# First full kernel: per-request LoRA residual folded into a language-routed top-2 MoE-LoRA linear layer, with split float32r products and a seven-trip batch loop

A Trainium2 kernel in raw Bass, reviewed for correctness before it was run.

## The reference

~~~python
import numpy as np
import jax
import jax.numpy as jnp
def _softmax(x, axis=-1):
    return jax.nn.softmax(x, axis=axis)
def _gelu(x):
    return jax.nn.gelu(x, approximate=True)
def _silu(x):
    return jax.nn.silu(x)
def _sigmoid(x):
    return jax.nn.sigmoid(x)
def _layernorm(x, axis=-1, eps=1e-05):
    m = jnp.mean(x, axis=axis, keepdims=True)
    v = jnp.var(x, axis=axis, keepdims=True)
    return (x - m) / jnp.sqrt(v + eps)
def _scatter_add(tgt, idx, src, axis=0):
    return tgt.at[idx].add(src)
def _segment_sum(src, seg, n):
    return jax.ops.segment_sum(src, seg, n)
kernel_name = 'mk_cond_resid_d2_seqx_r2_091e92'
def setup_inputs(seed: int=0):
    np.random.seed(seed)
    _w = jnp.asarray
    def _rec_inputs():
        import jax
        import jax.numpy as jnp
        _rk = jax.random.key(seed)
        x = -7.109e-05 + 0.9999 * jax.random.normal(jax.random.fold_in(_rk, 1), (8, 512, 2048), jnp.float32)
        _lenS = 512 - jax.random.randint(jax.random.fold_in(_rk, 7), (8,), 0, max(1, 512 // 4) + 1, jnp.int32)
        _lenS2 = 512 - jax.random.randint(jax.random.fold_in(_rk, 8), (8,), 0, max(1, 512 // 4) + 1, jnp.int32)
        itok_B_4_50 = jax.random.randint(jax.random.fold_in(_rk, 11), (8,), 4, 51, jnp.int32)
        itok_B_0_7 = jax.random.randint(jax.random.fold_in(_rk, 12), (8,), 0, 8, jnp.int32)
        return (x, itok_B_4_50, itok_B_0_7)
    x, itok_B_4_50, itok_B_0_7 = _rec_inputs()
    def _L0_cond_setup():
        import jax, jax.numpy as jnp
        import numpy as np
        RANK = 16
        ALPHA = 16.0
        SCALING = ALPHA / RANK
        key = jax.random.key(seed)
        k1, k2, k3, k4 = jax.random.split(key, 4)
        batch, n_tok, d_in, d_out, n_adapters, rank = (8, 1024, 2048, 2048, 64, RANK)
        x = jax.random.normal(k1, (batch, n_tok, d_in), dtype=jnp.float32)
        A = jax.random.normal(k2, (n_adapters, d_out, rank), dtype=jnp.float32) * 0.02
        B = jax.random.normal(k3, (n_adapters, rank, d_in), dtype=jnp.float32)
        adapter_ids = jax.random.randint(k4, (batch,), 0, n_adapters, dtype=jnp.int32)
        return {'x': x, 'A': A, 'B': B, 'adapter_ids': adapter_ids}
    _L0_cond_all = _L0_cond_setup()
    _L0_cond_in = {k: v for k, v in _L0_cond_all.items() if k in ('A', 'B')}
    del _L0_cond_all
    def _L1_cond_setup():
        import jax, jax.numpy as jnp
        import numpy as np
        TOP_K = 2
        LANG_BIAS = 5.0
        SCALING = 32.0 / 16.0
        LANGUAGE_PAD_ID = -1
        key = jax.random.key(seed)
        ks = jax.random.split(key, 6)
        B, T, D, O, E, R = (4, 1024, 2048, 2048, 8, 16)
        x = jax.random.normal(ks[0], (B, T, D), dtype=jnp.float32)
        language_ids = jax.random.randint(ks[1], (B,), 0, E).astype(jnp.int64)
        W = jax.random.normal(ks[2], (O, D), dtype=jnp.float32) * (1.0 / np.sqrt(D))
        Wr = jax.random.normal(ks[3], (E, D), dtype=jnp.float32) * (1.0 / np.sqrt(D))
        A = jax.random.normal(ks[4], (E, R, D), dtype=jnp.float32) * (1.0 / np.sqrt(D))
        Bm = jax.random.normal(ks[5], (O, R), dtype=jnp.float32) * 0.0
        Bm = jnp.broadcast_to(Bm, (E, O, R)) + jax.random.normal(ks[5], (E, O, R), dtype=jnp.float32) * 0.02
        return {'x': x, 'language_ids': language_ids, 'W': W, 'Wr': Wr, 'A': A, 'B': Bm}
    _L1_cond_all = _L1_cond_setup()
    _L1_cond_in = {k: v for k, v in _L1_cond_all.items() if k in ('W', 'Wr', 'A', 'B')}
    del _L1_cond_all
    return {'x': x, 'itok_B_4_50': itok_B_4_50, 'itok_B_0_7': itok_B_0_7, 'L0_cond_A': _L0_cond_in['A'], 'L0_cond_B': _L0_cond_in['B'], 'L1_cond_W': _L1_cond_in['W'], 'L1_cond_Wr': _L1_cond_in['Wr'], 'L1_cond_A': _L1_cond_in['A'], 'L1_cond_B': _L1_cond_in['B']}
def reference(x, itok_B_4_50, itok_B_0_7, L0_cond_A, L0_cond_B, L1_cond_W, L1_cond_Wr, L1_cond_A, L1_cond_B):
    import jax
    import jax.numpy as jnp
    def _L0_cond_ref(x, A, B, adapter_ids):
        import jax, jax.numpy as jnp
        import numpy as np
        RANK = 16
        ALPHA = 16.0
        SCALING = ALPHA / RANK
        B_req = B[adapter_ids]
        A_req = A[adapter_ids]
        Bx = jnp.einsum('bni,bri->bnr', x, B_req)
        out = jnp.einsum('bnr,bor->bno', Bx, A_req)
        return out * SCALING
    def _L1_cond_ref(x, language_ids, W, Wr, A, B):
        import jax, jax.numpy as jnp
        import numpy as np
        TOP_K = 2
        LANG_BIAS = 5.0
        SCALING = 32.0 / 16.0
        LANGUAGE_PAD_ID = -1
        base = jnp.einsum('btd,od->bto', x, W)
        E = Wr.shape[0]
        logits = jnp.einsum('btd,ed->bte', x.astype(jnp.float32), Wr.astype(jnp.float32))
        expert_targets = language_ids
        valid = expert_targets >= 0
        tgt = jnp.where(valid, expert_targets, 0)
        bias = jax.nn.one_hot(tgt, E, dtype=logits.dtype) * LANG_BIAS
        bias = jnp.where(valid[:, None], bias, 0.0)
        logits = logits + bias[:, None, :]
        topw, topi = jax.lax.top_k(logits, TOP_K)
        weights = jax.nn.softmax(topw, axis=-1)
        gates = jnp.sum(jax.nn.one_hot(topi, E, dtype=weights.dtype) * weights[..., None], axis=-2)
        gates = gates.astype(x.dtype)
        h = jnp.einsum('btd,erd->bter', x, A)
        lora_out = jnp.einsum('bter,bte,eor->bto', h, gates, B)
        return base + SCALING * lora_out
    x = x + _L0_cond_ref(x, L0_cond_A, L0_cond_B, itok_B_4_50)
    x = x + _L1_cond_ref(x, itok_B_0_7, L1_cond_W, L1_cond_Wr, L1_cond_A, L1_cond_B)
    return x
_drawn_inputs = setup_inputs
def setup_inputs(seed=0):
    import zlib
    import numpy as np
    out = dict(_drawn_inputs(seed))
    spreads = {}
    factors = {}
    for name, (base, spread) in spreads.items():
        noise = np.random.default_rng([zlib.crc32(name.encode()), seed]).standard_normal(out[name].shape)
        drawn = base * np.exp(spread * noise) if base else spread * noise
        out[name] = jnp.asarray(drawn.astype(out[name].dtype))
    for name, factor in factors.items():
        out[name] = (out[name] * factor).astype(out[name].dtype)
    return out
~~~

## The kernel

A first version; none has passed the check yet.

The kernel computes both residual layers in one pass over x. It adds the identity to W, transposes it once into a DRAM scratch, and forms G = A0ᵀ(W+I)ᵀ for all eight requests, so the first adapter becomes a rank-16 correction to the main product. For the main product and G, every fp32 operand is split into a rounded float32r high part and a remainder, and three products give close to fp32 accuracy. A software pipeline over batches streams W pieces through a ring of four. Routing, gating and the next batch's transposes run inside the main product's time.

~~~python
import concourse.bass as bass
from concourse import mybir
from contextlib import ExitStack
class Count:
    def __init__(self, sem, per, start=0, step=1):
        self.sem, self.per, self.start, self.step = sem, per, start, step
    def after(self, batch, n):
        return (batch * self.per + (self.start + n)) * self.step
def adapted_moe_lora_kernel(nc, x, adapter_ids, language_ids, A0, B0, W, Wr, A, Bm, out):
    f32, f32r, i32, u32 = mybir.dt.float32, mybir.dt.float32r, mybir.dt.int32, mybir.dt.uint32
    ALU = mybir.AluOpType
    ACT = mybir.ActivationFunctionType
    P = 128
    NB, T, D = x.shape
    NAD, _, R = A0.shape
    E = Wr.shape[0]
    LANG_BIAS, SCALING = 5.0, 2.0
    KT = D // P
    TT = T // P
    CW = 512
    NC = D // CW
    OJ = CW // P
    ER = E * R
    NAUX = ER + E
    AW = NAUX + R
    PPC = KT + 1
    PIECES = NC * PPC
    RING = 4
    AHEAD = RING - 1
    PAIRS = NC * KT // 2
    WBUF = 4
    XQ = 4
    NXQ = KT // XQ
    assert NB * R == P and ER == P and PIECES % RING == 0 and PAIRS % WBUF == 0 and TT == OJ == 4
    wt_scr = nc.dram_tensor("wt_scr", (NC, KT // 2, P, 2, CW), f32, kind="Internal").ap()
    g_scr = nc.dram_tensor("g_scr", (2, P, D + NAUX), f32, kind="Internal").ap()
    ctx = ExitStack()
    with ctx:
        def sem(name):
            return ctx.enter_context(nc.semaphore(name))
        def sb(name, shape, dt, c=ctx):
            return c.enter_context(nc.sbuf_tensor(name, shape, dt))
        ident = sb("ident", [P, P], f32)
        iota = sb("iota", [P, E], f32)
        bias = sb("bias", [P, NB, E], f32)
        awb = sb("awb", [P, KT, 2, AW], f32r)
        b0t = sb("b0t", [P, KT, P], f32)
        bt = sb("bt", [P, D], f32)
        s1 = ExitStack()
        with s1:
            NW = 3
            HK = KT // 2
            NG = 4
            an = sb("an", [P, D], f32, s1)
            wrn = sb("wrn", [E, D], f32, s1)
            b0n = sb("b0n", [P, D], f32, s1)
            bn = sb("bn", [P, E, KT, R], f32, s1)
            bnj = sb("bnj", [P, KT, ER], f32, s1)
            a0n = sb("a0n", [P, KT, P], f32, s1)
            a0h = sb("a0h", [P, KT, P], f32r, s1)
            a0l = sb("a0l", [P, KT, P], f32r, s1)
            wn = [sb(f"wn{i}", [P, OJ, HK * P], f32, s1) for i in range(NW)]
            wst = sb("wst", [P, 2 * NG, CW], f32, s1)
            gwh = sb("gwh", [P, NG, CW], f32r, s1)
            gwl = sb("gwl", [P, NG, CW], f32r, s1)
            gs = sb("gs", [P, 2, CW], f32r, s1)
            gx = sb("gx", [P, NAUX], f32, s1)
            gx2 = sb("gx2", [P, NAUX], f32, s1)
            ids = sb("ids", [1, NB], i32, s1)
            lid = sb("lid", [P, NB], i32, s1)
            lidf = sb("lidf", [P, NB], f32, s1)
            ioi = sb("ioi", [P, E], i32, s1)
            tp = [s1.enter_context(nc.psum_tensor(f"tp{i}", [P, CW], f32)) for i in range(2)]
            xp = [s1.enter_context(nc.psum_tensor(f"xp{i}", [P, CW], f32)) for i in range(2)]
            gp = [s1.enter_context(nc.psum_tensor(f"gp{i}", [P, CW], f32)) for i in range(2)]
            gxp = s1.enter_context(nc.psum_tensor("gxp", [P, 2, AW], f32))
            d_ids, d_lid, d_a, d_b0, d_bn, d_a0 = (sem(n) for n in ("d_ids", "d_lid", "d_a", "d_b0", "d_bn", "d_a0"))
            d_w = [sem(f"d_w{i}") for i in range(NW)]
            d_ws = [sem(f"d_ws{i}") for i in range(NG)]
            d_g = sem("d_g")
            c_pool, c_diag, c_tp, c_st, c_gh, c_gl, c_gm = (
                sem(n) for n in ("c_pool", "c_diag", "c_tp", "c_st", "c_gh", "c_gl", "c_gm"))
            c_xp, c_xd, c_bp, c_ba, c_a0, c_b0, c_g, c_ga, c_gd, c_lang = (
                sem(n) for n in ("c_xp", "c_xd", "c_bp", "c_ba", "c_a0", "c_b0", "c_g", "c_ga", "c_gd",
                                 "c_lang"))
            a_v = A.rearrange("e r d -> (e r) d")
            w_v = W.rearrange("(c j p) (h n) -> c h p j n", c=NC, p=P, h=2)
            NP = NC * KT
            LAG = 2
            def on_diagonal(i):
                return OJ * (i // 2) // HK == i % 2
            def split_g_hi(e, c):
                e.wait_ge(c_gm, KT * (c + 1))
                e.wait_ge(d_g, 32 * c)
                e.copy(gs[:, 0, :], gp[c % 2][:, :]).then_inc(c_ga, 1)
            def split_g_lo(e, c):
                e.wait_ge(c_ga, c + 1)
                e.tensor_tensor(out=gs[:, 1, :], in0=gp[c % 2][:, :], in1=gs[:, 0, :].bitcast(f32),
                                op=ALU.subtract).then_inc(c_gd, 1)
            with nc.Block() as block:
                @block.gpsimd
                def _(e):
                    e.memset(ident[:, :], 0.0).then_inc(c_pool, 1)
                    e.iota(ioi[:, :], pattern=[[1, E]], base=0, channel_multiplier=0).then_inc(c_pool, 1)
                    e.wait_ge(c_pool, 2)
                    e.affine_select(out=ident[:, :], in_=ident[:, :], compare_op=ALU.not_equal, fill=1.0, base=0,
                                    pattern=[[-1, P]], channel_multiplier=1).then_inc(c_pool, 1)
                    e.tensor_copy(iota[:, :], ioi[:, :]).then_inc(c_pool, 1)
                    e.wait_ge(d_bn, 16)
                    for m in range(E):
                        e.tensor_copy(bnj[:, :, m * R:(m + 1) * R], bn[:, m, :, :]).then_inc(c_pool, 1)
                @block.sync
                def _(e):
                    e.dma_start(an[:, :], a_v).then_inc(d_a, 16)
                    e.dma_start(wrn[:, :], Wr).then_inc(d_a, 16)
                    def load_w(i):
                        c, h = divmod(i, 2)
                        e.dma_start(wn[i % NW][:, :, :], w_v[c, h]).then_inc(d_w[i % NW], 16)
                    for i in range(NW):
                        load_w(i)
                    for n in range(0, NP, 2):
                        if n % HK == 0 and n and n // HK - 1 + NW < 2 * NC:
                            e.wait_ge(c_tp, n)
                            load_w(n // HK - 1 + NW)
                        e.wait_ge(c_st, n + 2)
                        e.dma_start(wt_scr[n // KT, n % KT // 2], wst[:, n % (2 * NG):n % (2 * NG) + 2, :])\
                         .then_inc(d_ws[n // 2 % NG], 16)
                        if n % KT == 2 and n > KT:
                            c = n // KT - 1
                            e.wait_ge(c_gd, c + 1)
                            for s in range(2):
                                e.dma_start(g_scr[s, :, c * CW:(c + 1) * CW], gs[:, s, :].bitcast(f32)).then_inc(d_g, 16)
                    e.wait_ge(c_gd, NC)
                    for s in range(2):
                        e.dma_start(g_scr[s, :, D - CW:D], gs[:, s, :].bitcast(f32)).then_inc(d_g, 16)
                    e.wait_ge(c_gd, NC + 2)
                    for s in range(2):
                        e.dma_start(g_scr[s, :, D:D + NAUX], gs[:, s, 0:NAUX].bitcast(f32)).then_inc(d_g, 16)
                    e.wait_ge(d_g, 32 * (NC + 1))
                    for i in range(NG):
                        e.wait_ge(d_ws[i], 16 * (NP // 2 // NG))
                @block.scalar
                def _(e):
                    e.dma_start(ids[:, :], adapter_ids.rearrange("(a n) -> a n", a=1)).then_inc(d_ids, 16)
                    e.dma_start(lid[:, :], language_ids.rearrange("(a n) -> a n", a=1).to_broadcast([P, NB]))\
                     .then_inc(d_lid, 16)
                    e.dma_start(bn[:, :, :, :], Bm.rearrange("e (p j) r -> p e j r", p=P)).then_inc(d_bn, 16)
                    e.wait_ge(d_ids, 16)
                    for b in range(NB):
                        a = e.value_load(ids[0:1, b:b + 1], min_val=0, max_val=NAD - 1)
                        e.dma_start(b0n[b * R:(b + 1) * R, :], B0[bass.ds(a, 1), :, :].rearrange("a r d -> (a r) d"))\
                         .then_inc(d_b0, 16)
                        e.dma_start(a0n[:, :, b * R:(b + 1) * R],
                                    A0[bass.ds(a, 1), :, :].rearrange("a (k p) r -> p (a k) r", p=P))\
                         .then_inc(d_a0, 16)
                    for k in range(KT):
                        e.wait_ge(c_xp, k + 1)
                        e.copy(awb[:, k, 0, 0:NAUX], xp[k % 2][:, 0:NAUX])
                        e.copy(b0t[:, k, :], xp[k % 2][:, NAUX:NAUX + P]).then_inc(c_b0, 1)
                    bt_v = bt[:, :].rearrange("c (p j) -> c j p", j=KT)
                    for q in range(KT // 4):
                        e.wait_ge(c_bp, q + 1)
                        e.copy(bt_v[:, 4 * q:4 * q + 4, :],
                               xp[q % 2][:, :].rearrange("c (j p) -> c j p", j=4)).then_inc(c_ba, 1)
                    e.wait_ge(c_b0, KT)
                    e.copy(awb[:, :, 0, NAUX:AW], b0t[:, :, 0:R]).then_inc(c_b0, 1)
                    e.wait_ge(d_a0, 16 * NB)
                    e.copy(a0h[:, :, :], a0n[:, :, :]).then_inc(c_a0, 1)
                    for n in range(NP):
                        e.wait_ge(c_tp, n + 1)
                        if n >= 2 * NG:
                            e.wait_ge(d_ws[n // 2 % NG], 16 * (n // 2 // NG))
                        e.copy(wst[:, n % (2 * NG), :], tp[n % 2][:, :]).then_inc(c_st, 1)
                        if n % KT == LAG and n > KT:
                            split_g_hi(e, n // KT - 1)
                    split_g_hi(e, NC - 1)
                    e.wait_ge(c_g, 1)
                    e.copy(gx[:, :], gxp[:, 1, 0:NAUX]).then_inc(c_ga, 1)
                    e.wait_ge(c_gd, NC + 1)
                    e.wait_ge(d_g, 32 * NC)
                    e.copy(gs[:, 0, 0:NAUX], gx2[:, :]).then_inc(c_ga, 1)
                @block.vector
                def _(e):
                    e.wait_ge(c_pool, 4)
                    e.wait_ge(d_lid, 16)
                    e.tensor_copy(lidf[:, :], lid[:, :]).then_inc(c_lang, 1)
                    e.wait_ge(c_lang, 1)
                    e.tensor_tensor(out=bias[:, :, :], in0=iota[:, :].unsqueeze(1).to_broadcast([P, NB, E]),
                                    in1=lidf[:, :].unsqueeze(2).to_broadcast([P, NB, E]), op=ALU.is_equal)\
                     .then_inc(c_lang, 1)
                    e.wait_ge(c_lang, 2)
                    e.tensor_scalar(bias[:, :, :], bias[:, :, :], LANG_BIAS, None, ALU.mult).then_inc(c_lang, 1)
                    for k in range(KT):
                        e.wait_ge(c_b0, k + 1)
                        e.tensor_tensor(out=awb[:, k, 1, 0:NAUX], in0=xp[k % 2][:, 0:NAUX],
                                        in1=awb[:, k, 0, 0:NAUX].bitcast(f32), op=ALU.subtract).then_inc(c_xd, 1)
                    e.wait_ge(c_b0, KT + 1)
                    e.tensor_tensor(out=awb[:, :, 1, NAUX:AW], in0=b0t[:, :, 0:R],
                                    in1=awb[:, :, 0, NAUX:AW].bitcast(f32), op=ALU.subtract).then_inc(c_xd, 1)
                    e.wait_ge(c_a0, 1)
                    e.tensor_tensor(out=a0l[:, :, :], in0=a0n[:, :, :], in1=a0h[:, :, :].bitcast(f32),
                                    op=ALU.subtract).then_inc(c_a0, 1)
                    def add_identity(i):
                        if not on_diagonal(i):
                            return
                        c, h = divmod(i, 2)
                        e.wait_ge(d_w[i % NW], 16 * (i // NW + 1))
                        for j in range(OJ):
                            at = (OJ * c + j) * P - h * HK * P
                            if at >= 0:
                                e.tensor_tensor(out=wn[i % NW][:, j, at:at + P], in0=wn[i % NW][:, j, at:at + P],
                                                in1=ident[:, :], op=ALU.add).then_inc(c_diag, 1)
                    add_identity(0)
                    for n in range(NP):
                        if n % HK == HK // 2 and n // HK + 1 < 2 * NC:
                            add_identity(n // HK + 1)
                        e.wait_ge(c_st, n + 1)
                        if n >= NG:
                            e.wait_ge(c_gm, n - NG + 1)
                        e.tensor_copy(gwh[:, n % NG, :], wst[:, n % (2 * NG), :]).then_inc(c_gh, 1)
                        e.wait_ge(c_gh, n + 1)
                        e.tensor_tensor(out=gwl[:, n % NG, :], in0=wst[:, n % (2 * NG), :],
                                        in1=gwh[:, n % NG, :].bitcast(f32), op=ALU.subtract).then_inc(c_gl, 1)
                        if n % KT == LAG and n > KT:
                            split_g_lo(e, n // KT - 1)
                    split_g_lo(e, NC - 1)
                    e.wait_ge(c_ga, NC + 1)
                    e.tensor_tensor(out=gx2[:, :], in0=gxp[:, 0, 0:NAUX], in1=gx[:, :], op=ALU.add)\
                     .then_inc(c_gd, 1)
                    e.wait_ge(c_ga, NC + 2)
                    e.tensor_tensor(out=gs[:, 1, 0:NAUX], in0=gx2[:, :], in1=gs[:, 0, 0:NAUX].bitcast(f32),
                                    op=ALU.subtract).then_inc(c_gd, 1)
                @block.tensor
                def _(e):
                    e.wait_ge(c_pool, 3)
                    e.wait_ge(d_a, 32)
                    e.wait_ge(d_b0, 16 * NB)
                    for k in range(KT):
                        if k >= 2:
                            e.wait_ge(c_xd, k - 1)
                        cols = slice(k * P, (k + 1) * P)
                        e.transpose(xp[k % 2][:, 0:ER], an[:, cols], ident[:, :])
                        e.transpose(xp[k % 2][:, ER:NAUX], wrn[:, cols], ident[0:E, 0:E])
                        e.transpose(xp[k % 2][:, NAUX:NAUX + P], b0n[:, cols], ident[:, :]).then_inc(c_xp, 1)
                    e.wait_ge(c_xd, KT)
                    e.wait_ge(c_pool, 4 + E)
                    for q in range(KT // 4):
                        if q >= 2:
                            e.wait_ge(c_ba, q - 1)
                        for j in range(4):
                            last = e.transpose(xp[q % 2][:, j * P:(j + 1) * P], bnj[:, 4 * q + j, :], ident[:, :])
                        last.then_inc(c_bp, 1)
                    def products_of_g(n):
                        c, k = divmod(n, KT)
                        if n == 0:
                            e.wait_ge(c_a0, 2)
                        if k == 0 and c >= 2:
                            e.wait_ge(c_gd, c - 1)
                        e.wait_ge(c_gl, n + 1)
                        s = n % NG
                        e.matmul(gp[c % 2][:, :], a0h[:, k, :], gwh[:, s, :], start=k == 0, stop=False)
                        e.matmul(gp[c % 2][:, :], a0h[:, k, :], gwl[:, s, :], start=False, stop=False)
                        last = e.matmul(gp[c % 2][:, :], a0l[:, k, :], gwh[:, s, :], start=False, stop=k == KT - 1)
                        return last
                    for n in range(NP + LAG):
                        if n < NP:
                            i = n // HK
                            if n % HK == 0:
                                e.wait_ge(d_w[i % NW], 16 * (i // NW + 1))
                                e.wait_ge(c_diag, OJ * sum(on_diagonal(m) for m in range(i + 1)))
                            if n >= 2:
                                e.wait_ge(c_st, n - 1)
                            for j in range(OJ):
                                at = n % HK * P
                                last = e.transpose(tp[n % 2][:, j * P:(j + 1) * P], wn[i % NW][:, j, at:at + P],
                                                   ident[:, :])
                            last.then_inc(c_tp, 1)
                        if n >= LAG:
                            products_of_g(n - LAG).then_inc(c_gm, 1)
                    e.wait_ge(c_xd, KT + 1)
                    for k in range(KT):
                        for s, w in enumerate((a0h, a0l)):
                            last = e.matmul(gxp[:, :, :], w[:, k, :], awb[:, k, :, :], start=k + s == 0,
                                            stop=k == KT - 1 and s == 1)
                    last.then_inc(c_g, 1)
        xh = sb("xh", [P, KT, T], f32r)
        xl = sb("xl", [P, KT, T], f32r)
        xst = [sb(f"xst{i}", [P, TT, XQ * P], f32) for i in range(2)]
        w32 = [sb(f"w32_{i}", [P, 2, CW], f32) for i in range(WBUF)]
        wh = sb("wh", [P, RING, CW], f32r)
        wl = sb("wl", [P, RING, CW], f32r)
        g48 = sb("g48", [P, D + NAUX], f32r)
        st48 = sb("st48", [P, TT, P], f32)
        bxt = sb("bxt", [P, T], f32r)
        aux = sb("aux", [P, TT, AW], f32)
        auxl = sb("auxl", [P, TT, AW], f32)
        lg = sb("lg", [P, TT, E], f32)
        mx = sb("mx", [P, TT, E], f32)
        ix = sb("ix", [P, TT, E], u32)
        ixf = sb("ixf", [P, TT, 2], f32)
        df = sb("df", [P, TT], f32)
        ex = sb("ex", [P, TT], f32)
        den = sb("den", [P, TT], f32)
        rec = sb("rec", [P, TT], f32)
        wt2 = sb("wt2", [P, TT, 2], f32)
        oh = sb("oh", [P, TT, 2, E], f32)
        ohw = sb("ohw", [P, TT, 2, E], f32)
        gate = sb("gate", [P, TT, E], f32)
        hg = sb("hg", [P, TT, ER], f32)
        hgh = sb("hgh", [P, T], f32r)
        hgl = sb("hgl", [P, T], f32r)
        ost = [sb(f"ost{t}", [P, CW], f32) for t in range(TT)]
        acc = [ctx.enter_context(nc.psum_tensor(f"acc{t}", [P, CW], f32)) for t in range(TT)]
        pa = ctx.enter_context(nc.psum_tensor("pa", [P, TT, CW], f32))
        XB = (2, 3)
        s_w = [sem(f"s_w{i}") for i in range(WBUF)]
        s_x = [sem(f"s_x{i}") for i in range(2)]
        s_o = [sem(f"s_o{t}") for t in range(TT)]
        s_g = sem("s_g")
        s_z = sem("s_z")
        w_in = [Count(s, PAIRS // WBUF, step=16) for s in s_w]
        x_in = [Count(s, NXQ // 2, step=16) for s in s_x]
        o_out = [Count(s, NC, step=16) for s in s_o]
        g_in = Count(s_g, 3, step=16)
        made_hi = Count(sem("s_wh"), PIECES)
        made_lo = Count(sem("s_wl"), PIECES)
        used = Count(sem("s_pe"), PIECES, AHEAD)
        summed = Count(sem("s_acc"), NC * TT)
        ev_act = Count(sem("s_eva"), NC * TT // 2, 1)
        ev_dve = Count(sem("s_evd"), NC * TT // 2, 1)
        x_tp = Count(sem("s_tp"), KT)
        x_hi = Count(sem("s_xh"), KT)
        x_lo = Count(sem("s_xl"), KT)
        aux_pe = Count(sem("s_aux"), 4)
        aux_act = Count(sem("s_axa"), 6)
        aux_dve = Count(sem("s_axd"), 13 + 2 * TT)
        b0_act = Count(sem("s_b0a"), 1)
        b0_dve = Count(sem("s_b0d"), 1)
        def chunk_tile(c, t):
            return TT // 2 * c + t // 2 + 1
        class Steps:
            def __init__(self):
                self.queues = {n: [] for n in ("pe", "act", "dve", "sp")}
            def add(self, engine, step, *args):
                self.queues[engine].append((step, args))
            def run(self, engine, e, b):
                for step, args in self.queues[engine]:
                    step(e, b, *args)
        def first(b):
            return isinstance(b, int) and b == 0
        def x_load(e, b, q):
            if q >= 2 or not first(b):
                e.wait_ge(x_tp.sem, x_tp.after(b, (q - 1) * XQ))
            e.dma_start(xst[q % 2][:, :, :],
                        x[bass.ds(b, 1), :, q * XQ * P:(q + 1) * XQ * P].rearrange("a (t p) n -> p (a t) n", p=P))\
             .then_inc(x_in[q % 2].sem, 16)
        def x_transpose(e, b, k):
            q = k // XQ
            if k % XQ == 0:
                e.wait_ge(x_in[q % 2].sem, x_in[q % 2].after(b, q // 2 + 1))
            if k >= 2 or not first(b):
                e.wait_ge(x_lo.sem, x_lo.after(b, k - 1))
            for t in range(TT):
                last = e.transpose(pa[:, XB[k % 2], t * P:(t + 1) * P], xst[q % 2][:, t, k % XQ * P:(k % XQ + 1) * P],
                                   ident[:, :])
            last.then_inc(x_tp.sem, 1)
        def x_split_hi(e, b, k):
            e.wait_ge(x_tp.sem, x_tp.after(b, k + 1))
            e.copy(xh[:, k, :], pa[:, XB[k % 2], :]).then_inc(x_hi.sem, 1)
        def x_split_lo(e, b, k):
            e.wait_ge(x_hi.sem, x_hi.after(b, k + 1))
            e.tensor_tensor(out=xl[:, k, :], in0=pa[:, XB[k % 2], :], in1=xh[:, k, :].bitcast(f32),
                            op=ALU.subtract).then_inc(x_lo.sem, 1)
        def x_block(s, k, shift):
            for engine, step in (("pe", x_transpose), ("act", x_split_hi), ("dve", x_split_lo)):
                s.add(engine, lambda e, b, k, step=step: step(e, b + shift, k), k)
        def w_load(e, b, n):
            c, kk = divmod(n % PAIRS, KT // 2)
            gone = n - WBUF
            pieces = gone // (KT // 2) * PPC + gone % (KT // 2) * 2 + 2
            if gone >= 0:
                e.wait_ge(made_lo.sem, made_lo.after(b, pieces))
            e.dma_start(w32[n % WBUF][:, :, :], wt_scr[c, kk]).then_inc(w_in[n % WBUF].sem, 16)
        def w_source(c, k):
            return bt[:, c * CW:(c + 1) * CW] if k == KT else w32[k // 2 % WBUF][:, k % 2, :]
        def w_split_hi(e, b, c, k):
            i = c * PPC + k
            if k < KT and k % 2 == 0:
                n = c * KT // 2 + k // 2
                e.wait_ge(w_in[n % WBUF].sem, w_in[n % WBUF].after(b, n // WBUF + 1))
            e.wait_ge(used.sem, used.after(b, i + 1 - RING))
            e.copy(wh[:, i % RING, :], w_source(c, k)).then_inc(made_hi.sem, 1)
        def w_split_lo(e, b, c, k):
            i = c * PPC + k
            e.wait_ge(made_hi.sem, made_hi.after(b, i + 1))
            e.tensor_tensor(out=wl[:, i % RING, :], in0=w_source(c, k), in1=wh[:, i % RING, :].bitcast(f32),
                            op=ALU.subtract).then_inc(made_lo.sem, 1)
        def three_products(e, o, h, l, s, start):
            e.matmul(o, h, wh[:, s, :], start=start, stop=False)
            e.matmul(o, h, wl[:, s, :], start=False, stop=False)
            return e.matmul(o, l, wh[:, s, :], start=False, stop=False)
        def products(e, b, c, k):
            i = c * PPC + k
            e.wait_ge(made_lo.sem, made_lo.after(b, i + 1))
            if k == KT and c == 0:
                e.wait_ge(aux_dve.sem, aux_dve.after(b, aux_dve.per))
            for t in range(TT):
                toks = slice(t * P, (t + 1) * P)
                if k == 0:
                    ev = (ev_dve, ev_act)[t % 2]
                    e.wait_ge(ev.sem, ev.after(b, chunk_tile(c - 1, t)))
                if k < KT:
                    last = three_products(e, acc[t][:, :], xh[:, k, toks], xl[:, k, toks], i % RING, k == 0)
                else:
                    last = three_products(e, acc[t][:, :], hgh[:, toks], hgl[:, toks], i % RING, False)
                if t == TT - 1:
                    last.then_inc(used.sem, 1)
                if k == KT:
                    e.matmul(acc[t][:, :], bxt[:, toks], g48[:, c * CW:(c + 1) * CW], start=False, stop=True)\
                     .then_inc(summed.sem, 1)
        def evacuate(e, b, c, t):
            e.wait_ge(summed.sem, summed.after(b, c * TT + t + 1))
            e.wait_ge(o_out[t].sem, o_out[t].after(b, c))
            if t % 2:
                e.copy(ost[t][:, :], acc[t][:, :]).then_inc(ev_act.sem, 1)
            else:
                e.tensor_copy(ost[t][:, :], acc[t][:, :]).then_inc(ev_dve.sem, 1)
        def store(e, b, c, t):
            ev = (ev_dve, ev_act)[t % 2]
            e.wait_ge(ev.sem, ev.after(b, chunk_tile(c, t)))
            e.dma_start(out[bass.ds(b, 1), t * P:(t + 1) * P, c * CW:(c + 1) * CW].rearrange("a p n -> p (a n)"),
                        ost[t][:, :]).then_inc(o_out[t].sem, 16)
        def g_load(e, b):
            e.wait_ge(summed.sem, summed.after(b, 0))
            for row, part in ((0, 0), (R, 0), (2 * R, 1)):
                e.dma_start(g48[row:row + R, :].bitcast(f32), g_scr[part, bass.ds(b * R, R), :]).then_inc(s_g, 16)
        def aux_sums(e, b):
            e.wait_ge(b0_dve.sem, b0_dve.after(b, 0))
            for t in range(TT):
                toks = slice(t * P, (t + 1) * P)
                for k in range(KT):
                    if t == 0:
                        e.wait_ge(x_lo.sem, x_lo.after(b, k + 1))
                    for s, w in enumerate((xh, xl)):
                        last = e.matmul(pa[:, t, 0:2 * AW], w[:, k, toks], awb[:, k, :, :].rearrange("p s n -> p (s n)"),
                                        start=k + s == 0, stop=k == KT - 1 and s == 1)
            last.then_inc(aux_pe.sem, 1)
        def wait_aux(e, b, pe=0, act=0, dve=0):
            for count, n in ((aux_pe, pe), (aux_act, act), (aux_dve, dve)):
                if n:
                    e.wait_ge(count.sem, count.after(b, n))
        def act_1(e, b):
            wait_aux(e, b, pe=1)
            e.copy(auxl[:, :, :], pa[:, :, AW:2 * AW]).then_inc(aux_act.sem, 1)
        def dve_1(e, b):
            wait_aux(e, b, act=1)
            e.tensor_tensor(out=aux[:, :, :], in0=pa[:, :, 0:AW], in1=auxl[:, :, :], op=ALU.add)\
             .then_inc(aux_dve.sem, 1)
        def act_2(e, b):
            wait_aux(e, b, dve=1)
            e.copy(st48[:, :, 0:R].bitcast(f32r), aux[:, :, NAUX:AW]).then_inc(aux_act.sem, 1)
            e.copy(st48[:, :, 2 * R:3 * R].bitcast(f32r), aux[:, :, NAUX:AW]).then_inc(aux_act.sem, 1)
        def dve_2(e, b):
            wait_aux(e, b, act=2)
            e.tensor_tensor(out=st48[:, :, R:2 * R], in0=aux[:, :, NAUX:AW], in1=st48[:, :, 0:R], op=ALU.subtract)\
             .then_inc(aux_dve.sem, 1)
        def pe_2(e, b):
            wait_aux(e, b, act=3, dve=2)
            for t in range(TT):
                last = e.transpose(pa[:, 0, t * P:(t + 1) * P], st48[:, t, :], ident[:, :])
            last.then_inc(aux_pe.sem, 1)
        def act_3(e, b):
            wait_aux(e, b, pe=2)
            e.copy(bxt[:, :], pa[:, 0, :]).then_inc(aux_act.sem, 1)
        def pe_3(e, b):
            wait_aux(e, b, act=4)
            e.wait_ge(s_g, g_in.after(b, 3))
            for t in range(TT):
                last = e.matmul(pa[:, t, 0:NAUX], bxt[:, t * P:(t + 1) * P], g48[:, D:D + NAUX], start=True, stop=True)
            last.then_inc(aux_pe.sem, 1)
        def dve_3(e, b):
            wait_aux(e, b, pe=3)
            e.tensor_tensor(out=aux[:, :, 0:NAUX], in0=aux[:, :, 0:NAUX], in1=pa[:, :, 0:NAUX], op=ALU.add)\
             .then_inc(aux_dve.sem, 1)
            wait_aux(e, b, dve=3)
            e.tensor_tensor(out=lg[:, :, :], in0=aux[:, :, ER:NAUX],
                            in1=bias[:, bass.ds(b, 1), :].to_broadcast([P, TT, E]), op=ALU.add)\
             .then_inc(aux_dve.sem, 1)
            wait_aux(e, b, dve=4)
            e.sem_inc(s_z, 1)
            for t in range(TT):
                e.max(mx[:, t, :], lg[:, t, :]).then_inc(aux_dve.sem, 1)
            wait_aux(e, b, dve=4 + TT)
            e.tensor_tensor(out=df[:, :], in0=mx[:, :, 1], in1=mx[:, :, 0], op=ALU.subtract).then_inc(aux_dve.sem, 1)
            for t in range(TT):
                e.max_index(ix[:, t, :], mx[:, t, :], lg[:, t, :]).then_inc(aux_dve.sem, 1)
        N3 = 5 + 2 * TT
        def act_4(e, b):
            wait_aux(e, b, dve=5 + TT)
            e.activation(ex[:, :], df[:, :], ACT.Exp).then_inc(aux_act.sem, 1)
        def dve_4(e, b):
            wait_aux(e, b, dve=N3)
            e.tensor_copy(ixf[:, :, :], ix[:, :, 0:2]).then_inc(aux_dve.sem, 1)
            wait_aux(e, b, act=5)
            e.tensor_scalar(den[:, :], ex[:, :], 1.0 / SCALING, 1.0 / SCALING, ALU.mult, ALU.add)\
             .then_inc(aux_dve.sem, 1)
            wait_aux(e, b, dve=N3 + 1)
            e.tensor_tensor(out=oh[:, :, :, :],
                            in0=iota[:, :].unsqueeze(1).unsqueeze(1).to_broadcast([P, TT, 2, E]),
                            in1=ixf[:, :, :].unsqueeze(3).to_broadcast([P, TT, 2, E]), op=ALU.is_equal)\
             .then_inc(aux_dve.sem, 1)
            wait_aux(e, b, dve=N3 + 2)
            e.reciprocal(wt2[:, :, 0], den[:, :]).then_inc(aux_dve.sem, 1)
            wait_aux(e, b, dve=N3 + 4)
            e.tensor_tensor(out=wt2[:, :, 1], in0=wt2[:, :, 0], in1=ex[:, :], op=ALU.mult).then_inc(aux_dve.sem, 1)
            wait_aux(e, b, dve=N3 + 5)
            e.tensor_tensor(out=ohw[:, :, :, :], in0=oh[:, :, :, :],
                            in1=wt2[:, :, :].unsqueeze(3).to_broadcast([P, TT, 2, E]), op=ALU.mult)\
             .then_inc(aux_dve.sem, 1)
        def dve_5(e, b):
            wait_aux(e, b, dve=N3 + 6)
            e.tensor_tensor(out=gate[:, :, :], in0=ohw[:, :, 0, :], in1=ohw[:, :, 1, :], op=ALU.add)\
             .then_inc(aux_dve.sem, 1)
            wait_aux(e, b, dve=N3 + 7)
            for t in range(TT):
                last = e.tensor_tensor(out=hg[:, t, :].rearrange("p (e r) -> p e r", e=E),
                                       in0=aux[:, t, 0:ER].rearrange("p (e r) -> p e r", e=E),
                                       in1=gate[:, t, :].unsqueeze(2).to_broadcast([P, E, R]), op=ALU.mult)
                last.then_inc(aux_dve.sem, 1)
        N5 = N3 + 7 + TT
        def pe_4(e, b):
            wait_aux(e, b, dve=N5)
            for t in range(TT):
                last = e.transpose(pa[:, 0, t * P:(t + 1) * P], hg[:, t, :], ident[:, :])
            last.then_inc(aux_pe.sem, 1)
        def act_5(e, b):
            wait_aux(e, b, pe=4)
            e.copy(hgh[:, :], pa[:, 0, :]).then_inc(aux_act.sem, 1)
        def dve_6(e, b):
            wait_aux(e, b, act=6)
            e.tensor_tensor(out=hgl[:, :], in0=pa[:, 0, :], in1=hgh[:, :].bitcast(f32), op=ALU.subtract)\
             .then_inc(aux_dve.sem, 1)
        aux_dve.per = N5 + 1
        def next_b0_hi(e, b):
            wait_aux(e, b, pe=1)
            e.copy(awb[:, :, 0, NAUX:AW], b0t[:, :, bass.ds((b + 1) * R, R)]).then_inc(b0_act.sem, 1)
        def next_b0_lo(e, b):
            e.wait_ge(b0_act.sem, b0_act.after(b, 1))
            e.tensor_tensor(out=awb[:, :, 1, NAUX:AW], in0=b0t[:, :, bass.ds((b + 1) * R, R)],
                            in1=awb[:, :, 0, NAUX:AW].bitcast(f32), op=ALU.subtract).then_inc(b0_dve.sem, 1)
        AUX_AT = {1: (("pe", pe_2), ("act", act_3)),
                  3: (("pe", pe_3), ("dve", dve_3)),
                  5: (("act", act_4), ("dve", dve_4)),
                  7: (("dve", dve_5),),
                  9: (("pe", pe_4), ("act", act_5), ("dve", dve_6))}
        def batch(more):
            s = Steps()
            pieces = [(c, k) for c in range(NC) for k in range(PPC)]
            def split(i):
                if i < PIECES:
                    s.add("act", w_split_hi, *pieces[i])
                    s.add("dve", w_split_lo, *pieces[i])
                    c, k = pieces[i]
                    n = c * KT // 2 + k // 2
                    if k < KT and k % 2 and (more or n + WBUF < PAIRS):
                        s.add("sp", w_load, n + WBUF)
            for i in range(AHEAD):
                split(i)
            s.add("pe", aux_sums)
            for engine, step in (("act", act_1), ("dve", dve_1), ("act", act_2), ("dve", dve_2)):
                s.add(engine, step)
            for i, (c, k) in enumerate(pieces):
                split(i + AHEAD)
                s.add("pe", products, c, k)
                if c == 0:
                    for engine, step in AUX_AT.get(k, ()):
                        s.add(engine, step)
                if more and c == 1 and k == 0:
                    s.add("act", next_b0_hi)
                    s.add("dve", next_b0_lo)
                    for q in range(2):
                        s.add("act", lambda e, b, q: x_load(e, b + 1, q), q)
                if more and c == NC - 1 and k < KT:
                    x_block(s, k, 1)
                    if k % XQ == XQ - 1 and k // XQ + 2 < NXQ:
                        s.add("act", lambda e, b, q: x_load(e, b + 1, q), k // XQ + 2)
                if k == KT:
                    for t in range(TT):
                        s.add(("dve", "act")[t % 2], evacuate, c, t)
                    for t in range(TT):
                        s.add("sp", store, c, t)
            if more:
                s.add("sp", lambda e, b: g_load(e, b + 1))
            return s
        start = Steps()
        for n in range(WBUF):
            start.add("sp", lambda e, b, n: w_load(e, b, n), n)
        start.add("sp", g_load)
        for q in range(2):
            start.add("act", x_load, q)
        for k in range(KT):
            x_block(start, k, 0)
            if k % XQ == XQ - 1 and k // XQ + 2 < NXQ:
                start.add("act", x_load, k // XQ + 2)
        body, final = batch(True), batch(False)
        def run(engine, e):
            start.run(engine, e, 0)
            with e.Fori(0, NB - 1) as b:
                body.run(engine, e, b)
            final.run(engine, e, NB - 1)
        with nc.Block() as block:
            @block.gpsimd
            def _(e):
                e.memset(g48[:, :].bitcast(f32), 0.0).then_inc(s_z, 1)
                e.memset(st48[:, :, :], 0.0).then_inc(s_z, 1)
            @block.sync
            def _(e):
                e.wait_ge(s_z, 2)
                run("sp", e)
                for t in range(TT):
                    e.wait_ge(o_out[t].sem, o_out[t].after(NB, 0))
            @block.scalar
            def _(e):
                e.wait_ge(s_z, 2)
                e.sem_inc(ev_act.sem, ev_act.start)
                run("act", e)
            @block.vector
            def _(e):
                e.wait_ge(s_z, 2)
                e.sem_inc(ev_dve.sem, ev_dve.start)
                run("dve", e)
            @block.tensor
            def _(e):
                e.wait_ge(s_z, 2)
                e.sem_inc(used.sem, used.start)
                run("pe", e)
_INS = ["x", "itok_B_4_50", "itok_B_0_7", "L0_cond_A", "L0_cond_B", "L1_cond_W", "L1_cond_Wr", "L1_cond_A", "L1_cond_B"]
_OUTS = [((8, 512, 2048), "float32")]
def kernel(**inputs):
    import numpy as _np
    import concourse.bacc as _bacc
    from concourse import mybir as _mybir
    from concourse.bass_utils import run_bass_kernel_spmd as _run
    nc = _bacc.Bacc("TRN2", target_bir_lowering=False, num_devices=1)
    arrays, args = {}, []
    for name in _INS:
        a = _np.ascontiguousarray(inputs[name])
        arrays[f"in_{name}_dram"] = a
        args.append(nc.dram_tensor(f"in_{name}_dram", a.shape, _mybir.dt.from_np(a.dtype), kind="ExternalInput").ap())
    for i, (shape, dtype) in enumerate(_OUTS):
        dt = _mybir.dt.from_np(_np.dtype(dtype))
        args.append(nc.dram_tensor(f"out_{i}_dram", shape, dt, kind="ExternalOutput").ap())
    adapted_moe_lora_kernel(nc, *args)
    r = _run(nc, [arrays], core_ids=[0])
    return r.results[0]["out_0_dram"]
~~~

## The check

The check is the build for the chip, then a run in the instruction-level simulator with its race detector on. The run must end, and the outputs must be finite and agree with the reference within bounds. The ways it can end:

A. it passes
B. a data race: two accesses to the same memory (SBUF, PSUM or DRAM) that nothing orders, a PSUM bank conflict among them
C. a semaphore race: a wait that different increments can meet, or an increment or clear that is not ordered with a wait and can change what the wait sees
D. deadlock or hang: instructions wait on each other for ever, whether the build finds the cycle, the simulator stops, or the run times out
E. NaN or inf turns up in an output or on the way
F. wrong values: finite, but they differ from the reference by more than the check allows
G. a read of memory that was never written or still holds another tile's data, or an access out of bounds
H. the build refuses the kernel: no space, an operand or instruction that the hardware rules do not allow, or a check of the builder such as low-precision accumulation
I. the chip stops the program with an error

## The review, before the run

**Space.** Persistent SBUF is about 36 KB per partition, the setup phase adds 153 KB and the main phase 148 KB. The peak is about 185 KiB, under the 208 KiB usable. PSUM is 7 banks in setup, then 4 (`acc`) + 4 (`pa`).

**Setup ring.** `wst` has 8 slots, and ACT refills slot n after `d_ws` and `c_tp`. DVE also reads `wst`, and ACT has no direct wait on that read. PE issues transpose n+8 only after `products_of_g(n+5)`, which waited for `c_gl >= n+6`, so the read is closed through PE. `tp` is guarded by `c_st >= n-1`, the `gwh`/`gwl` slots by `c_gm >= n-NG+1`, and `gp` by `c_gd >= c-1`. `gs` is reused only after `d_g >= 32*c`, and exactly that many increments have been issued by then. `d_g` ends at 160 = 32·5 and each `d_ws` at 128. Both are waited for before the second block reads the scratch.

**Identity.** The diagonal tiles are i = 0, 2, 5, 7, with four increments each. PE's `c_diag` sum matches, and the offsets stay within 0..896.

**Weight ring.** `used` starts at 3, so `used.after(b, i+1-RING)` is 68b+i. That is the count after piece i-4, and 68 % 4 = 0 keeps the slots aligned across batches. The load of pair n+4 waits for `made_lo` of pair n, which follows ACT's read through `made_hi`. `w_in` gets 8 loads per slot per batch, matching `n // WBUF + 1`.

**Accumulators.** For c=0, `chunk_tile(-1,t)` is -1 or 0. With start 1 the wait is 8b or 8b+1, which is the previous batch's last evacuation. `ost` is guarded by `o_out.after(b,c)`, and the final wait of 512 matches 32 stores per tile.

**Aux chain.** DVE increments are 1, 2, 3, 4, then 8 (max), 9 (df), 13 (index), 14–19 (gates), 20, 24 (hg), 25. `aux_dve.per = N5 + 1` gives 25. ACT makes 6 and PE 4. Bank 0 of `pa` passes from sums to transpose to product to transpose, with a wait each time. Banks 2 and 3 return to x transposes only at c=3, after PE waited for 25 at c=0.

**x and g48.** `xh[:, k]` is overwritten after transpose k, which PE issues behind `products(3,k)`. `xst` reuse waits give 16(b+1)-4 and 16(b+1). `g_load` waits for all 16 sums of the batch. `next_b0_hi` waits for the aux sums that read `awb`.

**Odd line.** `e.sem_inc(s_z, 1)` in `dve_3` raises a semaphore that other engines wait on at entry. Every `wait_ge(s_z, 2)` precedes it: SP through its weight and g loads, ACT through its splits, PE through `pe=3`. It does no harm.

**Deadlock.** The queues are in order. Splits run three pieces ahead, and each aux step waits only on work queued earlier. The c=3 x loads wait on transposes already queued. No cycle was found.

**Uninitialised reads.** `st48` columns 48–127 and `g48` rows 48–127 are zeroed, so the K=128 correction product sees no NaN. Each PSUM accumulation begins with `start`.

**Numerics.** The lo parts are exact differences rounded once. `den` = (1+ex)/2 folds in the scale 2. Bias, top-2 and the column order (e r) agree with `bt`.

**DVE operands.** No instruction has two PSUM inputs, and all SBUF inputs start at partition 0.

**Least trust.** What remains is build legality. `g48` is a float32r matmul operand, yet it is written through `.bitcast(f32)` by memset and DMA. The values are already rounded, but a builder that insists on a rounding producer would refuse it. The store view `"a p n -> p (a n)"` merges a size-1 axis whose stride does not match. It needs the size-1 case to be handled. Some ordering also relies on in-order completion, such as the first `awb` copy, which carries no increment of its own.

Chances: A 54, B 8, C 5, D 5, E 1, F 6, G 3, H 17, I 1.

Forecast: A

## The result

The version passed the check.

## Why

The pass shows that the build accepted the kernel, that the race detector raised nothing, and that the values met the bounds. No run with a part removed is shown, so the reasons below come from reading the code; each "slip" is not run.

**Weight ring.** `used` starts at 3, so `e.wait_ge(used.sem, used.after(b, i + 1 - RING))` waits for 68b + i, the value after piece i−4. Since 68 is a multiple of 4, slot `i % RING` stays aligned over all eight batches. The start enters both `e.sem_inc(used.sem, used.start)` and `after`, so it cancels; raising the semaphore by 4 while `after` still counted from 3 would have let ACT overwrite `wh` while piece i−4 was still being multiplied.

**Accumulator reuse.** At `k == 0`, PE waits for `ev.after(b, chunk_tile(c - 1, t))`. For c = 0 this is 8b for tiles 0 and 1, and 8b + 1 for tiles 2 and 3. With the start of 1, these are exactly the counts once that tile's last evacuation in the previous batch is done. Each `acc[t]` fills one bank and only one engine evacuates it. The four interleaved groups therefore never share a bank in which a second `start` could clear the first group's bits, as the PSUM page of the Trainium skill describes.

**The banks of `pa`.** They pass from x transposes to sums, transposes, correction products and back. `x_split_lo` waits for `x_hi`, so ACT and DVE do not read one bank together. PE waits for `x_lo.after(b, k - 1)` before it writes that bank again. `aux_dve.per = N5 + 1` sets 25, the true number of DVE increments. `Count` was built with 21, but `after` is evaluated only when the steps run, after this assignment. Had 21 stayed, counts would have drifted by four per batch and the wait before `products(0, KT)` would have passed early.

**Buffers carried across batches.** `xh[:, k, :]` is overwritten only after transpose k of the next batch, which PE queues behind `products(3, k)`, its last reader. `g_load` waits for all 16 `summed` increments. `next_b0_hi` waits for `pe=1`, so `awb` changes only after the sums that read it.

**The extra increment.** `e.sem_inc(s_z, 1)` in `dve_3` raises a semaphore on which SP, ACT, PE and DVE itself wait at entry. The first one follows `wait_aux(e, b, pe=3)`. `pe_3` waited for `act=4` and for `s_g`, so PE, ACT and SP had already passed `e.wait_ge(s_z, 2)`, and DVE passed its own in program order. No later wait on `s_z` exists. Placed before DVE's first step, with nothing yet received from PE, ACT or SP, the increment would not have been ordered after their entry waits, but by DVE's own wait it would still have followed both Pool increments that those waits count.

**Setup.** ACT refills `wst` with no direct wait on DVE's read. PE supplies it: transpose n + 8 follows `products_of_g(n + 5)`, which waited for `c_gl >= n + 6`. `gs` is held by `e.wait_ge(d_g, 32 * c)`, exactly the increments issued by then.

**Values.** `st48` and `g48` are zeroed where no step writes, so the full-height correction product adds zeros. The three 16-row blocks are hi·hi, lo·hi and hi·lo. `den` holds (1 + ex)/2, so the reciprocal already carries the factor 2.

**Not settled.** The margin to the numerical bound is unknown. So is how the builder came to accept `g48`, a float32r operand filled through `.bitcast(f32)`; only its acceptance is shown.

## On a chip

The simulator pass does not show how the chip rounds float32r operands, nor how close a top-2 near-tie would come to flipping; nothing shown settles either. The VectorE page of the Trainium skill also warns that dense completion increments from several engines can deadlock trn2, and this kernel increments semaphores on nearly every step of every engine.

## The review in hindsight

The forecast was right. What decided it was counting against real numbers rather than trusting names: the aux chain added up to 25, the ring waits came to 68b + i, and the `wst` reuse was closed through PE's wait on `c_gl`. The line most likely to look like a semaphore race, `e.sem_inc(s_z, 1)`, was handled by showing that each other engine's entry wait comes before it.

The largest doubt, 17 for H, rested on the `.bitcast(f32)` writes to `g48` and on the size-1 merge in the store view. The build accepted both, so the doubt was fair but unconfirmed.

One sentence is loose. It calls the wait values 8b and 8b+1 "the previous batch's last evacuation". The value 8b is that engine's second-to-last evacuation, which is the last one for tiles 0 and 1. The conclusion holds, because each bank needs only its own tile.

The review also quoted `aux_dve.per = N5 + 1` without saying that the counter is built with 21 and corrected later, nor why that is safe.

## What to carry to other kernels

When a raw kernel counts semaphores over a dynamic loop, add up the increments of one trip and compare the sum with the per-trip constant, and check when that constant is read if it is reassigned. For a buffer with no direct wait, follow the chain through the third engine and compare its lag with the ring size. For an extra increment, list every wait on that semaphore and show that each one is already past, or that the increment cannot change what it sees. On VectorE, check that each step that reads the previous step's output waits on it, since the Trainium skill's VectorE page reports stale same-engine reads without one.
